# A change to a kernel

A Trainium2 kernel in raw Bass. Each change is traced through the code before it is run; then its result is given, and at the end why.

## The inputs

From the reference program:

~~~python
kernel_name = 'mk_gnn_resnorm_d2_gnn_r32_424d79'
~~~

The reference program's inputs, by name, type and shape:

~~~text
x: float32 [3125, 128]
src: int32 [100000]
dst: int32 [100000]
edge_type_9: int32 [100000]
L0_gnn_W_msg: float32 [128, 128]
L0_gnn_b_msg: float32 [128]
L0_gnn_edge_embed: float32 [9, 128]
L0_gnn_W_ih: float32 [384, 128]
L0_gnn_W_hh: float32 [384, 128]
L0_gnn_b_ih: float32 [384]
L0_gnn_b_hh: float32 [384]
L1_gnn_w_self1: float32 [128, 256]
L1_gnn_w_neigh1: float32 [128, 256]
L1_gnn_b1: float32 [256]
L1_gnn_w_self2: float32 [256, 128]
L1_gnn_w_neigh2: float32 [256, 128]
L1_gnn_b2: float32 [128]
~~~

## The kernel

This version passes the check below. Parts that the changes do not touch are left out, as marked.

~~~python
import concourse.bass as bass
from concourse import mybir
from contextlib import ExitStack
N, E, F, H2, NTYPE = 3125, 100000, 128, 256, 9
P = 128
TILES = -(-N // P)
LAST = N - (TILES - 1) * P
LASTW = 64
DW = (TILES - 1) * P + LASTW
CHUNKS = -(-E // P)
FULL = E // P
TAIL = E - FULL * P
U = 6
V = U // 2
SHARES = ((0, 1, 2), (3, 4, 5), (6, 7))
LEAST = len(SHARES)
assert CHUNKS < 1 << 10 and -(-CHUNKS // U) < 1 << 8 and TILES * -(-CHUNKS // U) < 1 << 12
LAG = 3
DIVIDE = -(-(1 << 16) // U)
assert all(n * DIVIDE >> 16 == n // U for n in range(CHUNKS + U)) and (CHUNKS + U) * DIVIDE < 1 << 24
CP = CHUNKS + LEAST * U
DIGITS, GROUPS, BITS = 8, 3, 3
MAIN = GROUPS * P
# ... lines 24 to 35 stand in the diff
    fp32, bf16, fp16 = mybir.dt.float32, mybir.dt.bfloat16, mybir.dt.float16
# ... lines 37 to 39 left out
    ds = bass.ds
    ctx = ExitStack()
    top = [nc.sbuf_base + (-nc.sbuf_base) % 32]
# ... lines 43 to 47 left out
    def place(region, name, shape, dt):
        t = nc.alloc_sbuf_tensor_at(name, shape, dt, offset=region[0])
        region[0] += nbytes(shape, dt)
        return t
    def region(size):
        at = top[0]
        top[0] += size + (-size) % 32
        return at
    def sb(name, shape, dt):
        return place(top, name, shape, dt)
    part_bytes = TILES * PARTS * F * 2
    AT_at = region(TILES * DW * 2)
    AT = place([AT_at], "AT", [P, TILES, DW], bf16)
    A_at, B_at, W_at = region(part_bytes), region(part_bytes), region(CP * NTYPE * 2 + TURNED * 4 + 64)
# ... lines 62 to 95 stand in the diff
    Cn = sb("Cn", [P, 4 * (NC + 1), NTYPE], fp32)
    c_stage = sb("c_stage", [P, 4, NTYPE], fp32)
    count = sb("count", [P, TILES, DIGITS], fp32)
    ident = sb("ident", [P, P], fp32)
    ones = sb("ones", [P, P], fp32)
    before = sb("before", [TILES, TILES], fp32)
# ... lines 102 to 105 left out
    shifted = sb("shifted", [1, 2 * 32], i32)
    entries = sb("entries", [1, 32], i32)
    verdict = sb("verdict", [P, 1], fp32)
# ... lines 109 to 121 stand in the diff
    b1_s = sb("b1_s", [F, 2], fp32)
    b2_b = sb("b2_b", [P, F], fp32)
    stats = sb("stats", [P, 4, 6], fp32)
    meanvar = sb("meanvar", [P, 4, 2], fp32)
# ... lines 126 to 132 stand in the diff
    g_src = place(r, "g_src", [P, CP], i32)
    g_dst_i = place(r, "g_dst_i", [P, CP], i32)
# ... lines 135 to 139 left out
    g_sum = place(r, "g_sum", [P, 4 * (NC + 1), F], fp32)
    g_stage = place(r, "g_stage", [P, 4, F], fp32)
    assert r[0] <= A_at
    with ctx:
        PS = ctx.enter_context(nc.psum_tensor("PS", [P, 8, 512], fp32))
        sems = {}
        def sem(name):
# ... lines 147 to 159 stand in the diff
            lo = (entry & 1023).with_bounds(min_val=0, max_val=CHUNKS - 1)
            nb = ((entry >> 10) & 255).with_bounds(min_val=LEAST, max_val=-(-CHUNKS // U))
            st = (entry >> 18).with_bounds(min_val=0, max_val=TILES * -(-CHUNKS // U))
            return lo, nb, st
        def settle(eng, name):
            eng.sem_inc(sem(name), 1)
        def by_twos(q, start, end):
            return q.with_bounds(min_val=start, max_val=end - 2 + (end - start) % 2)
# ... lines 168 to 171 left out
        def general_rows(dve, v, general):
            def call(n):
                with dve.If(general):
# ... lines 175 to 182 left out
                    with dve.Fori(0, CHUNKS) as c:
                        dve.wait_ge(sem("g_used"), c + n * CHUNKS)
                        v.tensor_scalar(g_onehot[:, :], g_iota[:, :], g_dst[:, ds(c, 1)], None, ALU.is_equal).then_inc(sem("g_onehot_set"), 1)
                        if n == 0:
                            v.tensor_scalar(g_rows[:, 0:NTYPE], g_iota[:, 0:NTYPE], g_typ[:, ds(c, 1)], None, ALU.is_equal).then_inc(sem("g_types_set"), 1)
                        else:
                            v.tensor_copy(g_idx[:, :], g_src[:, ds(c, 1)]).then_inc(sem("g_idx_set"), 1)
                with dve.Else():
# ... lines 191 to 197 stand in the diff
            return is_general(eng)
        @block.sync
        def _(sp):
# ... lines 201 to 205 left out
            sp.dma_start(first_i[:, 0:FULL], dst_c[0:1, :].partition_broadcast(TILES)).then_inc(sem("ends_in"), 16)
            sp.dma_start(first_i[:, FULL:CHUNKS], dst_t[0:1, :].partition_broadcast(TILES)).then_inc(sem("ends_in"), 16)
# ... lines 208 to 218 stand in the diff
                for ti, m, t in ((g_dst_i, dst_c, dst_t), (g_src, src_c, src_t), (g_typ_i, typ_c, typ_t)):
                    sp.dma_start(ti[:, 0:FULL], m).then_inc(sem("g_edges_in"), 16)
# ... lines 221 to 240 stand in the diff
                    at, tile_rows = dram[ds(q * 512, LASTW), :], sl[0:LASTW, 0:F]
                else:
                    at = dram[ds(q * 512, 512), :].rearrange("(t p) f -> p t f", p=P)
                    tile_rows = sl[:, :].rearrange("p (t f) -> p t f", f=F)
                to, of = (at, tile_rows) if store else (tile_rows, at)
                sp.dma_start(to, of).then_inc(sem(name), 16)
# ... lines 247 to 288 left out
        def _(pool):
# ... lines 290 to 301 left out
            g.memset(ident[:, :], 0.0).then_inc(sem("filled"), 1)
# ... lines 303 to 305 left out
            g.affine_select(out=ident[:, :], in_=ident[:, :], compare_op=ALU.not_equal, fill=1.0,
                            base=0, pattern=[[-1, P]], channel_multiplier=1).then_inc(sem("consts"), 1)
# ... lines 308 to 313 stand in the diff
            with pool.Fori(1, TILES, 2) as t:
                t = by_twos(t, 1, TILES)
                for n in range(2):
                    if n == 0:
                        _, _, st = tile_entry(pool, t)
                        pool.wait_ge(sem("D_set"), st * 2)
                        tile_iota(t + 1, 0)
                    else:
# ... lines 322 to 334 stand in the diff
                g.memset(g_sum[:, TILES:, :], 0.0)
# ... lines 336 to 339 left out
            def gather(call, table_dram):
# ... lines 341 to 346 left out
                with pool.Else():
# ... lines 348 to 362 stand in the diff
                pool.wait_ge(sem("p1_x1_out"), 16 * (NC + 1))
            with pool.Else():
# ... lines 365 to 375 left out
        def _(dve):
# ... lines 377 to 416 left out
            dve.wait_ge(sem("edges_set"), 1)
# ... lines 418 to 424 stand in the diff
            def one_hots(c0, k, par, between_halves=lambda: None):
                for h in range(2):
# ... lines 427 to 429 left out
                    dve.wait_ge(sem("items_done"), k * U + V * (h + 1))
# ... lines 431 to 433 left out
                    for u in range(h * V, h * V + V):
                        v.tensor_scalar(S[:, u, :], iota_h[:, :], src_col[:, ds(c0 + u, 1)], src_w[:, ds(c0 + u, 1)],
                                        ALU.is_equal, ALU.mult).then_inc(sem("S_set"), 1)
            def edge_rows(t, par, between):
                lo, nb, st = tile_entry(dve, t)
                dve.wait_ge(sem("iota_t_set"), t + 1)
                for i in range(LEAST - 1):
                    one_hots(first_chunk(lo, i), st + i, par, lambda: between(i))
# ... lines 442 to 473 stand in the diff
            then(v.tensor_scalar(flag[:, 0:1], PS[0:1, 7, 0:1], float(E), None, ALU.not_equal))
            v.tensor_copy(flag_i[:, 0:1], flag[:, 0:1]).then_inc(sem("flag_set"), 1)
            general = is_general_after_flag(dve)
# ... lines 477 to 483 left out
            def inverse_degrees(q, w):
                if not isinstance(q, int) or q > 0:
                    dve.wait_ge(sem("p2_deg_sum"), q)
                    dve.wait_ge(sem("p2_low"), q - 1)
# ... lines 488 to 514 stand in the diff
                ins.then_inc(sem(f"{name}_norm"), 1)
                dve.wait_ge(sem(f"{name}_norm"), 3 * q + 1)
                dve.wait_ge(sem(done), q)
                settle(dve, "dve_settled")
                for n in range(k):
                    ins = v.bn_aggr(meanvar[0:rows, n, :], stats[0:rows, n, :])
                ins.then_inc(sem(f"{name}_norm"), 1)
                dve.wait_ge(sem(f"{name}_sd"), q + 1)
                v.reciprocal(rstd[0:rows, 0:k], sd[0:rows, 0:k]).then_inc(sem(f"{name}_norm"), 1)
                dve.wait_ge(sem(f"{name}_norm"), 3 * q + 3)
                for n in range(k):
# ... lines 526 to 534 stand in the diff
            dve.wait_ge(sem("p1_low"), NC + 1)
# ... lines 536 to 593 left out
        def _(pe):
            mm = nc.tensor.matmul
# ... lines 596 to 598 left out
            mm(PS[0:1, 6, 32:32 + TILES], tcol[:, 5:6], ident[0:TILES, 0:TILES], start=True, stop=True)
            mm(PS[0:1, 6, 64:64 + TILES], tcol[:, 5:6], before[:, :], start=True, stop=True).then_inc(sem("table_rows"), 1)
# ... lines 601 to 612 stand in the diff
                        pe.wait_ge(sem("S_set"), k * U + (u + 1))
                        if u % V == 0:
                            pe.wait_ge(sem("D_set"), k * 2 + (u // V + 1))
# ... lines 616 to 622 stand in the diff
                    pe.wait_ge(sem("packedT_in"), t)
                for g in range(GROUPS + 1):
                    ins = nc.tensor.transpose(PS[:, 4, g * P:(g + 1) * P], packed[:, g * P:(g + 1) * P], ident[:, :])
# ... lines 626 to 653 stand in the diff
                    per = 4 * F // width * width if n else 512
# ... lines 655 to 676 left out
            def agg_staged(name, q, w, bank=0):
                pe.wait_ge(sem(f"{name}_sum_staged"), q + 1)
                for n in range(-(-w // P)):
                    rows = min(P, w - n * P)
                    ins = nc.tensor.transpose(PS[:, bank, n * P:n * P + rows], g_stage[0:rows, n, :], ident[0:rows, 0:rows])
                ins.then_inc(sem(f"{name}_agg"), 1)
            def agg_share(name, parts, q, w, share):
                with pe.If(general):
                    if share == 2:
                        agg_staged(name, q, w)
# ... lines 687 to 693 stand in the diff
                    if share == 2:
                        ins.then_inc(sem(f"{name}_agg"), 1)
                pe.nop()
            def turn_types(name, q, w):
                pe.wait_ge(sem(f"{name}_types_staged"), q + 1)
                for n in range(-(-w // P)):
# ... lines 700 to 750 stand in the diff
                with pe.Else():
                    for j in range(j0, j1):
# ... lines 753 to 775 stand in the diff
            def chunk_inputs(q, w):
                bank = 2 if isinstance(q, int) and q == 0 else 1
# ... lines 778 to 812 left out
            pe.wait_ge(sem("p1_low"), NC + 1)
# ... lines 814 to 887 left out
        def _(act):
            a = nc.scalar
            def packed_out(t, par):
                act.wait_ge(sem("tiles_summed"), t + 1)
# ... lines 892 to 894 left out
            def packedT_in(t):
                act.wait_ge(sem("turned"), t + 1)
                act.wait_ge(sem("digits_taken"), t * DIGITS)
                a.activation(packedT[:, :], PS[:, 4, :], ACT.Copy).then_inc(sem("packedT_in"), 1)
            def store_digits(t, w, some=range(DIGITS)):
                for f in some:
                    act.wait_ge(sem("digits_taken"), t * DIGITS + f + 1)
                    at, n = plane(f)
# ... lines 903 to 908 stand in the diff
                    for share in SHARES:
                        store_digits(t - LAG, P, share)
                if not isinstance(t, int) or t >= 1:
                    packed_out(t - 1, par)
# ... lines 913 to 930 stand in the diff
            packedT_in(TILES - 1)
            store_digits(TILES - 1, LASTW)
            general = is_general_after_flag(act)
# ... lines 934 to 950 left out
            def sqrt_var(name, q, rows, k):
                act.wait_ge(sem(f"{name}_norm"), 3 * q + 2)
                a.activation(sd[0:rows, 0:k], meanvar[0:rows, 0:k, 1:2].rearrange("p t a -> p (t a)"), ACT.Sqrt, bias=eps[0:rows, :]).then_inc(sem(f"{name}_sd"), 1)
            def high_parts(name, target, full, rest, q, last):
                rows, k = (LASTW, 1) if last else (P, 4)
                if last:
                    act.wait_ge(sem("x1p_zeroed" if name == "p1" else "xp_zeroed"), 1)
                a.activation(target[0:rows, ds(4 * q, k), 0, :], full[0:rows, 0:k * F].rearrange("p (t f) -> p t f", f=F), ACT.Copy).then_inc(sem(f"{name}_hi"), 1)
                act.wait_ge(sem(f"{name}_rest"), q + 1)
                a.activation(target[0:rows, ds(4 * q, k), 1, :], rest[0:rows, 0:k * F].rearrange("p (t f) -> p t f", f=F), ACT.Copy).then_inc(sem(f"{name}_mid"), 1)
            def stage_types(name, q):
                a.activation(c_stage[:, :, :], Cn[:, ds(4 * q, 4), :], ACT.Copy).then_inc(sem(f"{name}_types_staged"), 1)
            def stage_sums(name, q):
                settle(act, "act_settled")
                with act.If(general):
# ... lines 966 to 1006 stand in the diff
                act.wait_ge(sem("p2_x1T"), q + 1)
                act.wait_ge(sem("p2_h_sum"), 2 * q)
                a.activation(slot[3][:, 0:w], PS[:, 2 if isinstance(q, int) and q == 0 else 1, 0:w], ACT.Copy).then_inc(sem("p2_x1c"), 1)
# ... lines 1010 to 1064 left out
~~~

## The check

Each version is built for the chip and then run in the instruction-level simulator with its race detector on. The run must end, and the outputs must be finite and agree with the reference within bounds. A version can fail by a data race, a semaphore race, a deadlock, NaN or inf, wrong values, a read of memory that it has not written, or a refusal by the build. The simulator fills memory that was never written with NaN and refuses most reads of bytes that still belong to an earlier tile. The race detector takes semaphore waits and drains, with what follows from them, as order. Queue order serves between TensorE's matmuls and transposes, except in the row-tile case below; on another engine it does not order a compute instruction's write after an earlier compute instruction's read, whatever the distance. It also counts as data races, when nothing orders them, two engines on one PSUM bank and 32-partition quadrant, reads included; two matmuls from different row tiles of one tiling mode into one bank and quadrant; and two Pool instructions in which different Q7 cores both read or both write the same 16 partitions, the cores being counted from each operand's start partition. A wait on an engine's compute instruction covers its earlier compute instructions. Most reads of SBUF or PSUM bytes last written under another tensor's name are refused, padding included.

## Change 1, to the kernel above

~~~diff
--- before.py
+++ after.py
@@ -24,12 +24,16 @@
 assert DIGITS * BITS <= 24 and DIGITS * GROUPS == TILES - 1
 SPAN = MAIN + (LAST + -LAST % 4)
 TURNED = MAIN + P
-PLANES = TURNED + (DIGITS - 1) * MAIN
+RING = 4
+PLANES = TURNED + (RING - 1) * MAIN
 PAD_DST = 4000
 CENTER = N // 2
 NC = TILES // 4
 PARTS = 3
-CUTS = {"early": (0, 14, 22, TILES), "p1": (0, 7, 12, TILES), "p2": (0, 9, 18, TILES)}
+CUTS = (0, 9, 18, TILES)
+EARLY = 4
+EARLY_BANKS = (2, 3, 5, 6)
+EARLY_CUTS = (0, 7, 13, 19, TILES)
 SCRATCH = 2048
 def graph_kernel(nc, x, xT, dst_c, dst_t, src_c, src_t, typ_c, typ_t, wmsgT, bmsg, embed, wihT, whhT,
                  bgate, wself1, wneigh1, b1, wself2, wneigh2, b2, x1_dram, y_dram, res_dram, out):
@@ -62,34 +66,35 @@
     r = [A_at]
     digits = place(r, "digits", [P, PLANES], i32)
     packedT = place(r, "packedT", [P, TURNED], i32)
+    S = place(r, "S", [P, U, SPAN], bf16)
     D = place(r, "D", [P, U, P], bf16)
-    bmsg_b, emb_s = (place(r, n, [NTYPE, F], fp32) for n in ("bmsg_b", "emb_s"))
+    dst2 = place(r, "dst2", [P, CP, 2], fp16)
     assert r[0] <= A_at + part_bytes
-    r = [A_at]
+    sums_at = A_at + part_bytes - 5 * 2048
+    assert all(sums_at + 2048 * (q - 1) >= A_at + 4 * PARTS * F * 2 * q for q in range(1, 6))
+    sums = [place([sums_at + 2048 * n], f"sums_{n + 1}", [P, 512], fp32) for n in range(5)]
+    late_x = {n: place([at], f"x_{n}", [P, 512], fp32) for n, at in ((1, sums_at - 2048), (3, sums_at + 2048), (5, B_at))}
+    r = [AT_at]
     raw_dst, raw_src, raw_typ = (place(r, n, [P, CP], i32) for n in ("raw_dst", "raw_src", "raw_typ"))
     first_i = place(r, "first_i", [TILES, CHUNKS], i32)
     last_i = place(r, "last_i", [TILES, CHUNKS], i32)
-    r = [AT_at]
     src_high = place(r, "src_high", [P, CP], i32)
     src_low = place(r, "src_low", [P, CP], i32)
     src_digit = place(r, "src_digit", [P, CP], i32)
     typ_h = place(r, "typ_h", [P, CP], fp16)
     passed = place(r, "passed", [TILES, CHUNKS], bf16)
-    r = [B_at]
-    dst2 = place(r, "dst2", [P, CP, 2], fp16)
-    src_col = place(r, "src_col", [P, CP], fp32)
-    src_w = place(r, "src_w", [P, CP], fp32)
-    S = place(r, "S", [P, U, SPAN], bf16)
-    assert r[0] <= B_at + part_bytes
+    bmsg_b, emb_s = (place(r, n, [NTYPE, F], fp32) for n in ("bmsg_b", "emb_s"))
+    xstage = place(r, "xstage", [P, TILES, F], fp32)
     r = [W_at]
     T = place(r, "T", [P, NTYPE, CP], bf16)
     packed = place(r, "packed", [P, TURNED], fp32)
     x1p = place([A_at], "x1p", [P, TILES, PARTS, F], bf16)
     xp = place([B_at], "xp", [P, TILES, PARTS, F], bf16)
-    xstage = place([W_at], "xstage", [P, TILES, F], fp32)
     slot = [place([W_at + 2048 * k], f"slot{k}", [P, 512], fp32) for k in range(8)]
     assert W_at + 8 * 2048 <= top[0]
+    iota_at = top[0]
     iota_h = sb("iota_h", [P, SPAN], fp16)
+    sums.append(place([iota_at], "sums_6", [P, LASTW], fp32))
     tile_off = sb("tile_off", [P, TILES + 1], fp32)
     iota_t = sb("iota_t", [P, 2, P], fp16)
     zero = sb("zero", [P, P], bf16)
@@ -109,13 +114,19 @@
     flag = sb("flag", [1, 4], fp32)
     flag_i = sb("flag_i", [1, 4], i32)
     ideg = sb("ideg", [P, TILES], fp32)
-    wmsg_s = sb("wmsg_s", [F, F], fp32)
-    wih_s = sb("wih_s", [F, 3, F], fp32)
-    whh_s = sb("whh_s", [F, 3, F], fp32)
-    ws1 = sb("ws1", [F, 2, F], fp32)
-    wn1 = sb("wn1", [F, 2, F], fp32)
-    ws2 = sb("ws2", [F, 2, F], fp32)
-    wn2 = sb("wn2", [F, 2, F], fp32)
+    Z_at = region(15 * F * 4)
+    r = [Z_at]
+    wmsg_s = place(r, "wmsg_s", [F, F], fp32)
+    wih_s = place(r, "wih_s", [F, 3, F], fp32)
+    whh_s = place(r, "whh_s", [F, 3, F], fp32)
+    ws1 = place(r, "ws1", [F, 2, F], fp32)
+    wn1 = place(r, "wn1", [F, 2, F], fp32)
+    ws2 = place(r, "ws2", [F, 2, F], fp32)
+    wn2 = place(r, "wn2", [F, 2, F], fp32)
+    r = [Z_at]
+    src_col = place(r, "src_col", [P, CP], fp32)
+    src_w = place(r, "src_w", [P, CP], fp32)
+    assert r[0] <= Z_at + 15 * F * 4
     emb_b = sb("emb_b", [NTYPE, F], fp32)
     gate_b = sb("gate_b", [F, 6], fp32)
     rz_b = sb("rz_b", [F, 2], fp32)
@@ -126,7 +137,7 @@
     sd = sb("sd", [P, 4], fp32)
     rstd = sb("rstd", [P, 4], fp32)
     eps = sb("eps", [P, 1], fp32)
-    print('TOP', top[0], nc.sbuf_usable_end)
+    assert top[0] <= nc.sbuf_usable_end, (top[0], nc.sbuf_usable_end)
     r = [AT_at]
     g_iota = place(r, "g_iota", [P, TILES * P], fp32)
     g_onehot = place(r, "g_onehot", [P, TILES * P], fp32)
@@ -147,13 +158,14 @@
             if name not in sems:
                 sems[name] = ctx.enter_context(nc.semaphore(name))
             return sems[name]
-        weights = [(wmsg_s[:, :], wmsgT), (wih_s[:, :, :], wihT.rearrange("k (g m) -> k g m", g=3)),
+        matrices = [(wmsg_s[:, :], wmsgT), (wih_s[:, :, :], wihT.rearrange("k (g m) -> k g m", g=3)),
                    (whh_s[:, :, :], whhT.rearrange("k (g m) -> k g m", g=3)),
                    (ws1[:, :, :], wself1.rearrange("k (g m) -> k g m", g=2)),
                    (wn1[:, :, :], wneigh1.rearrange("k (g m) -> k g m", g=2)),
                    (ws2[:, :, :], wself2.rearrange("(g k) m -> k g m", g=2)),
                    (wn2[:, :, :], wneigh2.rearrange("(g k) m -> k g m", g=2)),
-                   (emb_s[:, :], embed), (bmsg_b[:, :], bmsg.partition_broadcast(NTYPE)),
+                   ]
+        weights = [(emb_s[:, :], embed), (bmsg_b[:, :], bmsg.partition_broadcast(NTYPE)),
                    (gate_b[:, :], bgate), (b1_s[:, :], b1), (b2_b[:, :], b2.partition_broadcast(P))]
         def tile_entry(eng, t):
             entry = eng.value_load(entries[0:1, ds(t, 1)], min_val=0, max_val=(1 << 30) - 1)
@@ -191,7 +203,14 @@
                     dve.nop()
             return call
         def plane(f):
-            return (TURNED + (f - 1) * MAIN, MAIN) if f else (0, TURNED)
+            at = f % RING
+            return (TURNED + (at - 1) * MAIN if at else 0, MAIN if f else TURNED)
+        def s_at(q):
+            return sums[q - 1] if q else slot[0]
+        def x_at(q):
+            return late_x[q] if q % 2 else slot[2]
+        def sizes(q):
+            return (512, P, 4) if q < NC else (LASTW, LASTW, 1)
         block = ctx.enter_context(nc.Block())
         def is_general_after_flag(eng):
             eng.wait_ge(sem("flag_set"), 1)
@@ -208,11 +227,13 @@
             sp.dma_start(last_i[:, 0:FULL], dst_c[P - 1:P, :].partition_broadcast(TILES)).then_inc(sem("ends_in"), 16)
             for to, of in weights:
                 sp.dma_start(to, of).then_inc(sem("weights_in"), 16)
-            sp.wait_ge(sem("tiles_summed"), TILES)
             for c in range(NC):
                 sp.dma_start(xstage[:, 4 * c:4 * c + 4, :],
                              x[512 * c:512 * c + 512, :].rearrange("(t p) f -> p t f", p=P)).then_inc(sem(f"x_in{c}"), 16)
             sp.dma_start(xstage[0:LAST, TILES - 1, :], x[(TILES - 1) * P:N, :]).then_inc(sem(f"x_in{NC}"), 16)
+            sp.wait_ge(sem("tiles_summed"), TILES)
+            for to, of in matrices:
+                sp.dma_start(to, of).then_inc(sem("matrices_in"), 16)
             general = is_general_after_flag(sp)
             with sp.If(general):
                 sp.wait_ge(sem("g_pads_set"), 1)
@@ -221,20 +242,30 @@
                     sp.dma_start(ti[0:TAIL, FULL:FULL + 1], t).then_inc(sem("g_edges_in"), 16)
             with sp.Else():
                 sp.nop()
-            def pass1(q, w, cols, rows):
-                if not isinstance(q, int) or q > 0:
-                    sp.wait_ge(sem("p1_y"), q)
-                sp.dma_start(slot[2][:, 0:cols], xT[:, ds(q * 512, cols)]).then_inc(sem("p1_xT_in"), 16)
+            def x_load(q):
+                if q == 1:
+                    sp.wait_ge(sem("digits_stored"), (TILES + 1) * DIGITS)
+                elif q == 3:
+                    sp.wait_ge(sem("p1_m_sum"), 3)
+                elif q == 5:
+                    sp.wait_ge(sem("late_out"), 2)
+                elif q:
+                    sp.wait_ge(sem("p1_y"), q - 1)
+                cols = min(512, N - q * 512)
+                sp.dma_start(x_at(q)[:, 0:cols], xT[:, q * 512:q * 512 + cols]).then_inc(sem("p1_xT_in"), 16)
+            def x1_store(q):
                 sp.wait_ge(sem("p1_x1"), q + 1)
-                if rows == P:
-                    sp.dma_start(x1_dram[ds(q * 512, 512), :].rearrange("(t p) f -> p t f", p=P),
-                                 slot[5][:, :].rearrange("p (t f) -> p t f", f=F)).then_inc(sem("p1_x1_out"), 16)
+                if q < NC:
+                    sp.dma_start(x1_dram[q * 512:q * 512 + 512, :].rearrange("(t p) f -> p t f", p=P),
+                                 slot[6][:, :].rearrange("p (t f) -> p t f", f=F)).then_inc(sem("p1_x1_out"), 16)
                 else:
-                    sp.dma_start(x1_dram[ds(q * 512, LASTW), :], slot[5][0:LASTW, 0:F]).then_inc(sem("p1_x1_out"), 16)
-            sp.wait_ge(sem("x_split"), NC + 1)
-            with sp.Fori(0, NC) as q:
-                pass1(q, 512, 512, P)
-            pass1(NC, LASTW, LAST, LASTW)
+                    sp.dma_start(x1_dram[q * 512:q * 512 + LASTW, :], slot[6][0:LASTW, 0:F]).then_inc(sem("p1_x1_out"), 16)
+            x_load(0)
+            x_load(1)
+            for q in range(NC + 1):
+                if q + 2 <= NC:
+                    x_load(q + 2)
+                x1_store(q)
             sp.wait_ge(sem("p1_x1_out"), 16 * (NC + 1))
             def rows_dma(dram, sl, q, last, store, name):
                 if last:
@@ -308,6 +339,7 @@
             def tile_iota(t, par):
                 g.tensor_tensor(iota_t[:, par, :], iota_h[:, 0:P], tile_off[:, ds(t, 1)].to_broadcast([P, P]), ALU.add).then_inc(sem("iota_t_set"), 1)
             g.memset(packed[:, SPAN:], 0.0)
+            g.memset(xp[:, TILES - 1, :, :], 0.0).then_inc(sem("xp_zeroed"), 1)
             tile_iota(0, 0)
             tile_iota(1, 1)
             pool.wait_ge(sem("entries_set"), 1)
@@ -322,13 +354,9 @@
                         _, _, st = tile_entry(pool, t + 1)
                         pool.wait_ge(sem("D_set"), st * 2)
                         tile_iota(t + 2, 1)
-            pool.wait_ge(sem("tiles_summed"), TILES)
-            g.memset(xp[:, TILES - 1, :, :], 0.0).then_inc(sem("xp_zeroed"), 1)
-            pool.wait_ge(sem("digits_stored"), (TILES + 1) * DIGITS)
-            g.memset(x1p[:, TILES - 1, :, :], 0.0).then_inc(sem("x1p_zeroed"), 1)
             general = is_general_after_flag(pool)
             with pool.If(general):
-                pool.wait_ge(sem("early_sums"), 1)
+                pool.wait_ge(sem("early_agg"), EARLY + 1)
                 g.memset(g_dst_i[:, FULL:CP], PAD_DST)
                 g.memset(g_src[:, FULL:CP], 0)
                 g.memset(g_typ_i[:, FULL:CP], 0)
@@ -348,15 +376,19 @@
                     pool.nop()
             def low_parts(name, target, q, last):
                 rows, k = (LASTW, 1) if last else (P, 4)
-                full = slot[5 if name == "p1" else 4][0:rows, 0:k * F].rearrange("p (t f) -> p t f", f=F)
-                rest = slot[6 if name == "p1" else 7][0:rows, 0:k * F].rearrange("p (t f) -> p t f", f=F)
+                full = slot[6 if name == "p1" else 4][0:rows, 0:k * F].rearrange("p (t f) -> p t f", f=F)
+                rest = slot[0 if name == "p1" else 7][0:rows, 0:k * F].rearrange("p (t f) -> p t f", f=F)
                 hi, mid, low = (target[0:rows, ds(4 * q, k), n, :] for n in range(PARTS))
                 pool.wait_ge(sem(f"{name}_hi"), q + 1)
                 g.tensor_tensor(rest, full, hi, ALU.subtract).then_inc(sem(f"{name}_rest"), 1)
                 pool.wait_ge(sem(f"{name}_mid"), q + 1)
                 g.tensor_tensor(low, rest, mid, ALU.subtract).then_inc(sem(f"{name}_low"), 1)
             gather(1, x)
-            with pool.Fori(0, NC) as q:
+            with pool.Fori(0, NC - 2) as q:
+                low_parts("p1", x1p, q, False)
+            pool.wait_ge(sem("p1_m_sum"), NC)
+            g.memset(x1p[:, TILES - 1, :, :], 0.0).then_inc(sem("x1p_zeroed"), 1)
+            for q in (NC - 2, NC - 1):
                 low_parts("p1", x1p, q, False)
             low_parts("p1", x1p, NC, True)
             with pool.If(general):
@@ -418,7 +450,7 @@
             def take_digits(t, some):
                 dve.wait_ge(sem("packedT_in"), t + 1)
                 for f in some:
-                    dve.wait_ge(sem("digits_stored"), t * DIGITS + (f + 1))
+                    dve.wait_ge(sem("digits_stored"), t * DIGITS + (f + 1 + DIGITS - RING))
                     at, n = plane(f)
                     v.tensor_scalar(digits[:, at:at + n], packedT[:, 0:n], BITS * f, (1 << BITS) - 1, ALU.logical_shift_right,
                                     ALU.bitwise_and).then_inc(sem("digits_taken"), 1)
@@ -442,32 +474,36 @@
                 between(LEAST - 1)
                 with dve.Fori(LEAST - 1, nb) as i:
                     one_hots(first_chunk(lo, i), st + i, par)
-            for t in range(LAG):
-                edge_rows(t, t % 2, lambda i: None)
-            with dve.Fori(LAG, TILES, 2) as t:
-                t = by_twos(t, LAG, TILES)
-                for n in range(2):
-                    edge_rows(t + n, (LAG + n) % 2, lambda i: take_digits(t + n - LAG, SHARES[i]))
             def x_rest(c):
                 dve.wait_ge(sem("x_hi"), c + 1)
                 rows, k = (P, 4) if c < NC else (LAST, 1)
                 staged = xstage[0:rows, 4 * c:4 * c + k, :]
                 v.tensor_tensor(staged, staged, xp[0:rows, 4 * c:4 * c + k, 0, :], ALU.subtract).then_inc(sem("x_rest"), 1)
-            x_rest(0)
-            for c in range(NC + 1):
+            def x_low(c):
+                dve.wait_ge(sem("x_mid"), c + 1)
                 rows, k = (P, 4) if c < NC else (LAST, 1)
-                if c < NC:
-                    x_rest(c + 1)
-                else:
-                    dve.wait_ge(sem("xp_zeroed"), 1)
-                rest = xstage[0:rows, 4 * c:4 * c + k, :]
                 mid, low = (xp[0:rows, 4 * c:4 * c + k, n, :] for n in (1, 2))
-                dve.wait_ge(sem("x_rest"), c + 1)
-                v.tensor_copy(mid, rest).then_inc(sem("x_mid"), 1)
-                dve.wait_ge(sem("x_mid"), c + 1)
-                v.tensor_tensor(low, rest, mid, ALU.subtract).then_inc(sem("x_split"), 1)
-            for t in range(TILES - LAG, TILES):
-                take_digits(t, range(DIGITS))
+                v.tensor_tensor(low, xstage[0:rows, 4 * c:4 * c + k, :], mid, ALU.subtract).then_inc(sem("x_split"), 1)
+            def split_x(t, i):
+                for c in ((0, 1), (2, 3), (4, 5, NC))[i] if t else ():
+                    (x_rest if t == 1 else x_low)(c)
+            for t in range(LAG):
+                edge_rows(t, t % 2, lambda i: split_x(t, i))
+            with dve.Fori(LAG, TILES, 2) as t:
+                t = by_twos(t, LAG, TILES)
+                for n in range(2):
+                    edge_rows(t + n, (LAG + n) % 2, lambda i: take_digits(t + n - LAG, SHARES[i]))
+            def sum_out(q):
+                dve.wait_ge(sem("early_agg"), q + 1)
+                bank = EARLY_BANKS[q] if q < EARLY else 0
+                v.tensor_copy(s_at(q)[:, :], PS[:, bank, :]).then_inc(sem("sums_out"), 1)
+            take_digits(TILES - 3, range(DIGITS))
+            dve.wait_ge(sem("tiles_summed"), TILES)
+            for q in range(EARLY):
+                sum_out(q)
+            take_digits(TILES - 2, range(DIGITS))
+            take_digits(TILES - 1, range(DIGITS))
+            sum_out(EARLY)
             dve.wait_ge(sem("digits_stored"), (TILES + 1) * DIGITS)
             v.tensor_reduce(verdict[:, :], count[:, :, :], AX.XY, ALU.add).then_inc(sem("verdict_set"), 1)
             dve.wait_ge(sem("verdict_sum"), 1)
@@ -488,27 +524,36 @@
                 for n in range(-(-w // P)):
                     ins = v.tensor_copy(slot[7][:, n * P:(n + 1) * P], ideg[:, ds(4 * q + n, 1)].to_broadcast([P, P]))
                 ins.then_inc(sem("p2_deg_rows"), 1)
-            def pass1(q, w, last):
-                rows, k = (LASTW, 1) if last else (P, 4)
-                sT, mT, x_, rr, zz, tt, nn = (slot[n][:, 0:w] for n in range(7))
+            def message_copy(q):
+                w = sizes(q)[0]
                 dve.wait_ge(sem("p1_m_sum"), q + 1)
-                v.tensor_copy(mT, PS[:, 3, 0:w]).then_inc(sem("p1_m"), 1)
+                dve.wait_ge(sem("p1_gates"), q)
+                v.tensor_copy(slot[1][:, 0:w], PS[:, 3, 0:w]).then_inc(sem("p1_m"), 1)
+            def new_input(q):
+                w = sizes(q)[0]
+                rr, tt = slot[3][:, 0:w], slot[5][:, 0:w]
                 dve.wait_ge(sem("p1_gates"), q + 1)
                 dve.wait_ge(sem("p1_r"), q + 1)
-                dve.wait_ge(sem("p1_x1_out"), 16 * q)
-                dve.wait_ge(sem("p1_low"), q)
+                dve.wait_ge(sem("p1_y"), q)
                 v.scalar_tensor_tensor(out=tt, in0=PS[:, 7, 0:w], scalar=gate_b[:, 5:6], in1=rr, op0=ALU.add, op1=ALU.mult).then_inc(sem("p1_t"), 1)
                 dve.wait_ge(sem("p1_t"), 2 * q + 1)
                 v.tensor_tensor(tt, tt, PS[:, 6, 0:w], ALU.add).then_inc(sem("p1_t"), 1)
+            def residual_rows(q):
+                w = sizes(q)[0]
+                x_, nn, zz, tt = (n[:, 0:w] for n in (x_at(q), slot[3], slot[4], slot[5]))
                 dve.wait_ge(sem("p1_n"), q + 1)
-                v.tensor_tensor(rr, x_, nn, ALU.subtract).then_inc(sem("p1_e"), 1)
-                v.tensor_tensor(tt, x_, nn, ALU.add).then_inc(sem("p1_e"), 1)
+                v.tensor_tensor(tt, x_, nn, ALU.subtract).then_inc(sem("p1_e"), 1)
                 dve.wait_ge(sem("p1_e"), 3 * q + 1)
-                v.tensor_tensor(zz, zz, rr, ALU.mult).then_inc(sem("p1_e"), 1)
+                v.tensor_tensor(nn, x_, nn, ALU.add).then_inc(sem("p1_e"), 1)
+                v.tensor_tensor(zz, zz, tt, ALU.mult).then_inc(sem("p1_e"), 1)
                 dve.wait_ge(sem("p1_e"), 3 * q + 3)
-                v.tensor_tensor(zz, zz, tt, ALU.add).then_inc(sem("p1_y"), 1)
+                v.tensor_tensor(zz, zz, nn, ALU.add).then_inc(sem("p1_y"), 1)
+            def pass1_norm(q):
+                _, rows, k = sizes(q)
                 dve.wait_ge(sem("p1_yT"), q + 1)
-                norm("p1", q, rows, k, lambda n: PS[0:rows, 3, n * F:(n + 1) * F], slot[5], "p1_x1")
+                dve.wait_ge(sem("p1_x1_out"), 16 * q)
+                dve.wait_ge(sem("p1_low"), q)
+                norm("p1", q, rows, k, lambda n: PS[0:rows, 0, n * F:(n + 1) * F], slot[6], "p1_x1")
             def norm(name, q, rows, k, row_of, to, done, par=None):
                 for n in range(k):
                     ins = v.bn_stats(stats[0:rows, n, :], row_of(n))
@@ -526,9 +571,15 @@
                     ins = v.tensor_scalar(to[0:rows, n * F:(n + 1) * F], row_of(n), meanvar[0:rows, n, 0:1],
                                           rstd[0:rows, n:n + 1], ALU.subtract, ALU.mult)
                 ins.then_inc(sem(done), 1)
-            with dve.Fori(0, NC) as q:
-                pass1(q, 512, False)
-            pass1(NC, LASTW, True)
+            message_copy(0)
+            for q in range(NC + 1):
+                new_input(q)
+                if q < NC:
+                    message_copy(q + 1)
+                if q:
+                    pass1_norm(q - 1)
+                residual_rows(q)
+            pass1_norm(NC)
             inverse_degrees(0, 512)
             dve.wait_ge(sem("p1_x1"), NC + 1)
             dve.wait_ge(sem("p1_hi"), NC + 1)
@@ -601,12 +652,28 @@
             mm(PS[:, 7, 0:16], zero[:, :], zero[:, 0:16], start=True, stop=True).then_inc(sem("items_done"), U)
             zeros = zero[:, 0:1].to_broadcast([P, 512])
             zeros_b = zero[:, 0:1].to_broadcast([P, SPAN + NTYPE])
+            def early_sum(q, j0, j1):
+                pe.wait_ge(sem("digits_stored"), (4 * q + 5) * DIGITS)
+                if j0 == 0:
+                    pe.wait_ge(sem("x_split"), NC + 1)
+                bank = EARLY_BANKS[q] if q < EARLY else 0
+                for j in range(j0, j1):
+                    for s in range(PARTS):
+                        ins = mm(PS[:, bank, :], xp[:, j, s, :], AT[:, j, q * 512:q * 512 + 512],
+                                 start=(j == 0 and s == 0), stop=(j == TILES - 1 and s == PARTS - 1))
+                if j1 == TILES:
+                    ins.then_inc(sem("early_agg"), 1)
+            def early_piece(t, n):
+                q, r = divmod(t - LAG - 4, 4)
+                if 0 <= q < EARLY:
+                    j0, j1 = EARLY_CUTS[r:r + 2]
+                    early_sum(q, j0 + (j1 - j0) * n // LEAST, j0 + (j1 - j0) * (n + 1) // LEAST)
             def count_tile(t, par):
                 lo, nb, st = tile_entry(pe, t)
-                if not isinstance(t, int) or t >= 2:
+                if t >= 2:
                     pe.wait_ge(sem("packed_out"), t - 1)
                 mm(PS[:, par, 0:SPAN + NTYPE], zero[:, :], zeros_b, start=True, stop=False)
-                with pe.Fori(0, nb) as i:
+                def batch(i):
                     k = st + i
                     c0 = first_chunk(lo, i)
                     for u in range(U):
@@ -616,7 +683,13 @@
                         rows = D[:, u, :]
                         mm(PS[:, par, 0:SPAN], rows, S[:, u, :], start=False, stop=False)
                         mm(PS[:, par, SPAN:SPAN + NTYPE], rows, T[:, :, ds(c0 + u, 1)].rearrange("p k a -> p (k a)"), start=False, stop=False).then_inc(sem("items_done"), 1)
+                for i in range(LEAST - 1):
+                    batch(i)
+                    early_piece(t, i)
+                with pe.Fori(LEAST - 1, nb) as i:
+                    batch(i)
                 mm(PS[:, par, 0:SPAN + NTYPE], zero[:, :], zeros_b, start=False, stop=True).then_inc(sem("tiles_summed"), 1)
+                early_piece(t, LEAST - 1)
             def turn_tile(t):
                 pe.wait_ge(sem("packed_out"), t + 1)
                 if not isinstance(t, int) or t > 0:
@@ -626,28 +699,15 @@
                 ins.then_inc(sem("turned"), 1)
             pe.wait_ge(sem("entries_set"), 1)
             count_tile(0, 0)
-            with pe.Fori(1, TILES, 2) as t:
-                t = by_twos(t, 1, TILES)
-                count_tile(t, 1)
+            for t in range(1, TILES):
+                count_tile(t, t % 2)
                 turn_tile(t - 1)
-                count_tile(t + 1, 0)
-                turn_tile(t)
-            def early_share(share):
-                for j in range(CUTS["early"][share], CUTS["early"][share + 1]):
-                    if j % 4 == 0:
-                        pe.wait_ge(sem("x_split"), j // 4 + 1)
-                    for s in range(PARTS):
-                        ins = mm(PS[:, 0, :], xp[:, j, s, :], AT[:, j, 0:512],
-                                 start=(j == 0 and s == 0), stop=(j == TILES - 1 and s == PARTS - 1))
-                return ins
             pe.wait_ge(sem("packed_out"), TILES)
-            pe.wait_ge(sem("digits_stored"), (4 + 1) * DIGITS)
-            early_share(0)
+            early_sum(EARLY, 0, 8)
             turn_tile(TILES - 1)
-            early_share(1)
+            early_sum(EARLY, 8, TILES)
             pe.wait_ge(sem("verdict_set"), 1)
             mm(PS[0:1, 7, 0:1], ones[:, 0:1], verdict[:, :], start=True, stop=True).then_inc(sem("verdict_sum"), 1)
-            early_share(2).then_inc(sem("early_sums"), 1)
             general = is_general_after_flag(pe)
             def general_sum(n, width):
                 with pe.If(general):
@@ -687,7 +747,7 @@
                     else:
                         pe.nop()
                 with pe.Else():
-                    for j in range(CUTS[name][share], CUTS[name][share + 1]):
+                    for j in range(CUTS[share], CUTS[share + 1]):
                         for s in range(PARTS):
                             ins = mm(PS[:, 0, 0:w], parts[:, j, s, :], AT[:, j, ds(q * 512, w)],
                                      start=(j == 0 and s == 0), stop=(j == TILES - 1 and s == PARTS - 1))
@@ -700,51 +760,76 @@
                     rows = min(P, w - n * P)
                     ins = nc.tensor.transpose(PS[0:NTYPE, 2, n * P:n * P + rows], c_stage[0:rows, n, :], ident[0:rows, 0:rows])
                 ins.then_inc(sem(f"{name}_typeT"), 1)
-            def messages(q, w):
-                pe.wait_ge(sem("p1_s"), q + 1)
+            def messages(q):
+                w = sizes(q)[0]
                 pe.wait_ge(sem("p1_c"), q + 1)
-                pe.wait_ge(sem("p1_x1"), q)
-                mm(PS[:, 3, 0:w], wmsg_s[:, :], slot[0][:, 0:w], start=True, stop=False)
+                if q >= 5:
+                    pe.wait_ge(sem("late_out"), 2)
+                if q:
+                    pe.wait_ge(sem("p1_m"), q)
+                mm(PS[:, 3, 0:w], wmsg_s[:, :], s_at(q)[:, 0:w], start=True, stop=False)
                 mm(PS[:, 3, 0:w], emb_b[:, :], slot[7][0:NTYPE, 0:w], start=False, stop=True).then_inc(sem("p1_m_sum"), 1)
-            def gates(q, w):
+            def gates(q):
+                w = sizes(q)[0]
                 pe.wait_ge(sem("p1_m"), q + 1)
                 pe.wait_ge(sem("p1_xT_in"), 16 * (q + 1))
-                m, x_ = slot[1][:, 0:w], slot[2][:, 0:w]
+                if q:
+                    pe.wait_ge(sem("p1_z"), q)
+                    pe.wait_ge(sem("p1_t"), 2 * q)
+                m, x_ = slot[1][:, 0:w], x_at(q)[:, 0:w]
                 for g in range(2):
                     mm(PS[:, 4 + g, 0:w], wih_s[:, g, :], m, start=True, stop=False)
                     mm(PS[:, 4 + g, 0:w], whh_s[:, g, :], x_, start=False, stop=True)
                 mm(PS[:, 7, 0:w], whh_s[:, 2, :], x_, start=True, stop=True)
                 mm(PS[:, 6, 0:w], wih_s[:, 2, :], m, start=True, stop=True).then_inc(sem("p1_gates"), 1)
-            def rows_back(q, w):
+            def rows_back(q):
+                w = sizes(q)[0]
                 pe.wait_ge(sem("p1_y"), q + 1)
+                pe.wait_ge(sem("p1_x1"), q)
                 for n in range(-(-w // P)):
                     rows = min(P, w - n * P)
-                    ins = nc.tensor.transpose(PS[0:rows, 3, n * P:(n + 1) * P], slot[4][:, n * P:n * P + rows], ident[:, :])
+                    ins = nc.tensor.transpose(PS[0:rows, 0, n * P:(n + 1) * P], slot[4][:, n * P:n * P + rows], ident[:, :])
                 ins.then_inc(sem("p1_yT"), 1)
+            def late_sum(q, j0, j1):
+                w = sizes(q)[0]
+                if q == NC - 1 and j0 == 0:
+                    pe.wait_ge(sem("late_out"), 1)
+                with pe.If(general):
+                    if j1 == TILES:
+                        pe.sem_inc(sem("late_agg"), 1)
+                    else:
+                        pe.nop()
+                with pe.Else():
+                    for j in range(j0, j1):
+                        for s in range(PARTS):
+                            ins = mm(PS[:, 1, 0:w], xp[:, j, s, :], AT[:, j, q * 512:q * 512 + w],
+                                     start=(j == 0 and s == 0), stop=(j == TILES - 1 and s == PARTS - 1))
+                    if j1 == TILES:
+                        ins.then_inc(sem("late_agg"), 1)
+                pe.nop()
             def agg(name, parts, q, w, between):
-                if name == "p1":
-                    pe.wait_ge(sem("p1_s"), q)
-                elif not isinstance(q, int) or q > 1:
+                if not isinstance(q, int) or q > 1:
                     pe.wait_ge(sem("p2_n"), q)
                 for share in range(3):
                     agg_share(name, parts, q, w, share)
                     between[share]()
             pe.wait_ge(sem("digits_stored"), (TILES + 1) * DIGITS)
             pe.wait_ge(sem("types_ready"), 1)
-            turn_types("p1", 0, 512)
+            pe.wait_ge(sem("sums_out"), EARLY + 1)
             with pe.If(general):
-                agg_staged("p1", 0, 512)
+                for q in range(NC + 1):
+                    w = sizes(q)[0]
+                    if q >= 2:
+                        pe.wait_ge(sem("g_filled"), q - 1)
+                    for n in range(-(-w // P)):
+                        rows = min(P, w - n * P)
+                        ins = nc.tensor.transpose(PS[:, q % 2, n * P:n * P + rows], g_sum[0:rows, 4 * q + n, :], ident[0:rows, 0:rows])
+                    ins.then_inc(sem("g_turned"), 1)
+                pe.wait_ge(sem("g_filled"), NC + 1)
             with pe.Else():
-                mm(PS[:, 1, 0:16], zero[:, :], zero[:, 0:16], start=True, stop=True).then_inc(sem("p1_agg"), 1)
-            pe.nop()
-            def p1_step(q, w, wprev):
-                agg("p1", xp, q, w, [lambda: messages(q - 1, wprev), lambda: gates(q - 1, wprev),
-                                     lambda: rows_back(q - 1, wprev)])
-                pe.wait_ge(sem("p1_c"), q)
-                turn_types("p1", q, w)
-            with pe.Fori(1, NC) as q:
-                p1_step(q, 512, 512)
+                pe.nop()
             def p2_first(j0, j1):
+                pe.wait_ge(sem("late_out"), 2)
                 pe.wait_ge(sem("p1_low"), -(-j1 // 4))
                 with pe.If(general):
                     pe.nop()
@@ -753,23 +838,29 @@
                         for s in range(PARTS):
                             mm(PS[:, 1, :], x1p[:, j, s, :], AT[:, j, 0:512], start=(j == 0 and s == 0), stop=False)
                 pe.nop()
-            def messages_first():
-                p2_first(0, 5)
-                messages(NC - 1, 512)
-                p2_first(5, 6)
-            def gates_first():
-                gates(NC - 1, 512)
-                p2_first(6, 13)
-            agg("p1", xp, NC, LASTW, [messages_first, gates_first, lambda: None])
-            pe.wait_ge(sem("p1_c"), NC)
-            turn_types("p1", NC, LASTW)
-            rows_back(NC - 1, 512)
-            p2_first(13, 18)
-            messages(NC, LASTW)
-            p2_first(18, 19)
-            gates(NC, LASTW)
-            p2_first(19, 20)
-            rows_back(NC, LASTW)
+            fills = {0: (lambda: late_sum(NC, 0, TILES), lambda: late_sum(NC - 1, 0, 4)),
+                     1: (lambda: late_sum(NC - 1, 4, 9), lambda: late_sum(NC - 1, 9, 13)),
+                     2: (lambda: late_sum(NC - 1, 13, 18), lambda: late_sum(NC - 1, 18, 22)),
+                     3: (lambda: late_sum(NC - 1, 22, TILES), lambda: p2_first(0, 4)),
+                     4: (lambda: p2_first(4, 8), lambda: p2_first(8, 10)),
+                     5: (lambda: p2_first(10, 12), lambda: p2_first(12, 15)),
+                     6: (lambda: p2_first(15, 18), lambda: p2_first(18, 20))}
+            pe.wait_ge(sem("matrices_in"), 16 * len(matrices))
+            turn_types("p1", 0, 512)
+            pe.wait_ge(sem("p1_c"), 1)
+            turn_types("p1", 1, 512)
+            messages(0)
+            gates(0)
+            for q in range(NC + 1):
+                fills[q][0]()
+                if q < NC:
+                    messages(q + 1)
+                if q + 2 <= NC:
+                    turn_types("p1", q + 2, sizes(q + 2)[0])
+                fills[q][1]()
+                if q < NC:
+                    gates(q + 1)
+                rows_back(q)
             p2_first(20, TILES - 1)
             pe.wait_ge(sem("p1_done"), 1)
             general_sum(2, F)
@@ -903,6 +994,12 @@
                     a.activation(AT[:, f:f + n // P * DIGITS - DIGITS + 1:DIGITS, ds(t * P, w)],
                                  digits[:, at:at + n].rearrange("p (g m) -> p g m", m=P)[:, :, 0:w], ACT.Copy,
                                  accum_out=count[:, ds(t, 1), f:f + 1].rearrange("p a b -> p (a b)")).then_inc(sem("digits_stored"), 1)
+            for c in range(NC + 1):
+                rows, k = (P, 4) if c < NC else (LAST, 1)
+                act.wait_ge(sem(f"x_in{c}"), 16)
+                if c == NC:
+                    act.wait_ge(sem("xp_zeroed"), 1)
+                a.activation(xp[0:rows, 4 * c:4 * c + k, 0, :], xstage[0:rows, 4 * c:4 * c + k, :], ACT.Copy).then_inc(sem("x_hi"), 1)
             act.sem_inc(sem("digits_stored"), DIGITS)
             def tile_steps(t, par):
                 if not isinstance(t, int) or t >= LAG:
@@ -913,18 +1010,18 @@
                 if not isinstance(t, int) or t >= 2:
                     packedT_in(t - 2)
             for t in range(LAG):
+                if t == 2:
+                    for c in range(NC + 1):
+                        rows, k = (P, 4) if c < NC else (LAST, 1)
+                        act.wait_ge(sem("x_rest"), c + 1)
+                        a.activation(xp[0:rows, 4 * c:4 * c + k, 1, :], xstage[0:rows, 4 * c:4 * c + k, :], ACT.Copy).then_inc(sem("x_mid"), 1)
                 tile_steps(t, (t - 1) % 2)
+            act.wait_ge(sem("x_split"), NC + 1)
             with act.Fori(LAG, TILES, 2) as t:
                 t = by_twos(t, LAG, TILES)
                 for n in range(2):
                     tile_steps(t + n, n)
             packed_out(TILES - 1, (TILES - 1) % 2)
-            for c in range(NC + 1):
-                rows, k = (P, 4) if c < NC else (LAST, 1)
-                act.wait_ge(sem(f"x_in{c}"), 16)
-                if c == NC:
-                    act.wait_ge(sem("xp_zeroed"), 1)
-                a.activation(xp[0:rows, 4 * c:4 * c + k, 0, :], xstage[0:rows, 4 * c:4 * c + k, :], ACT.Copy).then_inc(sem("x_hi"), 1)
             store_digits(TILES - 3, P)
             packedT_in(TILES - 2)
             store_digits(TILES - 2, P)
@@ -966,41 +1063,57 @@
                     a.activation(g_stage[:, :, :], g_sum[:, ds(4 * q, 4), :], ACT.Copy).then_inc(sem(f"{name}_sum_staged"), 1)
                 with act.Else():
                     act.nop()
-            def sums_out(q, w):
-                act.wait_ge(sem("p1_agg"), q + 1)
+            def types_out(q):
+                w = sizes(q)[0]
+                act.wait_ge(sem("p1_typeT"), q + 1)
                 act.wait_ge(sem("p1_m_sum"), q)
-                a.activation(slot[0][:, 0:w], PS[:, 0, 0:w], ACT.Copy).then_inc(sem("p1_s"), 1)
-                act.wait_ge(sem("p1_typeT"), q + 1)
-                if not isinstance(q, int) or q < NC:
-                    stage_sums("p1", q + 1)
-                    stage_types("p1", q + 1)
                 a.activation(slot[7][0:NTYPE, 0:w], PS[0:NTYPE, 2, 0:w], ACT.Copy).then_inc(sem("p1_c"), 1)
-            def gate_functions(q, w):
+            def late_out(n, q):
+                w = sizes(q)[0]
+                act.wait_ge(sem("late_agg"), n)
+                with act.If(general):
+                    act.sem_inc(sem("late_out"), 1)
+                with act.Else():
+                    a.activation(s_at(q)[:, 0:w], PS[:, 1, 0:w], ACT.Copy).then_inc(sem("late_out"), 1)
+            def gate_functions(q):
+                w = sizes(q)[0]
                 act.wait_ge(sem("p1_gates"), q + 1)
                 act.wait_ge(sem("p1_y"), q)
                 a.activation(slot[3][:, 0:w], PS[:, 4, 0:w], ACT.Sigmoid, bias=rz_b[:, 0:1]).then_inc(sem("p1_r"), 1)
                 act.wait_ge(sem("p1_yT"), q)
-                a.activation(slot[4][:, 0:w], PS[:, 5, 0:w], ACT.Sigmoid, bias=rz_b[:, 1:2])
+                a.activation(slot[4][:, 0:w], PS[:, 5, 0:w], ACT.Sigmoid, bias=rz_b[:, 1:2]).then_inc(sem("p1_z"), 1)
                 act.wait_ge(sem("p1_t"), 2 * q + 2)
-                act.wait_ge(sem("p1_low"), q)
-                a.activation(slot[6][:, 0:w], slot[5][:, 0:w], ACT.Tanh, bias=gate_b[:, 2:3]).then_inc(sem("p1_n"), 1)
-            def normed(q, last):
-                sqrt_var("p1", q, LASTW if last else P, 1 if last else 4)
+                a.activation(slot[3][:, 0:w], slot[5][:, 0:w], ACT.Tanh, bias=gate_b[:, 2:3]).then_inc(sem("p1_n"), 1)
+            def normed(q):
+                _, rows, k = sizes(q)
+                sqrt_var("p1", q, rows, k)
                 act.wait_ge(sem("p1_x1"), q + 1)
-                high_parts("p1", x1p, slot[5], slot[6], q, last)
-            act.wait_ge(sem("x_split"), NC + 1)
-            stage_sums("p1", 0)
+                high_parts("p1", x1p, slot[6], slot[0], q, q == NC)
+            with act.If(general):
+                for q in range(NC + 1):
+                    w = sizes(q)[0]
+                    act.wait_ge(sem("g_turned"), q + 1)
+                    a.activation(s_at(q)[:, 0:w], PS[:, q % 2, 0:w], ACT.Copy).then_inc(sem("g_filled"), 1)
+            with act.Else():
+                act.nop()
             stage_types("p1", 0)
-            sums_out(0, 512)
-            with act.Fori(1, NC) as q:
-                gate_functions(q - 1, 512)
-                sums_out(q, 512)
-                normed(q - 1, False)
-            gate_functions(NC - 1, 512)
-            sums_out(NC, LASTW)
-            normed(NC - 1, False)
-            gate_functions(NC, LASTW)
-            normed(NC, True)
+            types_out(0)
+            stage_types("p1", 1)
+            types_out(1)
+            stage_types("p1", 2)
+            for q in range(NC + 1):
+                gate_functions(q)
+                if q == 0:
+                    late_out(1, NC)
+                if q == 3:
+                    late_out(2, NC - 1)
+                if q + 2 <= NC:
+                    types_out(q + 2)
+                if q + 3 <= NC:
+                    stage_types("p1", q + 3)
+                if q:
+                    normed(q - 1)
+            normed(NC)
             act.wait_ge(sem("p1_done"), 1)
             general_out(2)
             def inputs_out(q, w):
~~~

### Trace

1. Hunks in order.
- Constants: `RING = 4` digit planes, new `CUTS`, `EARLY`, `EARLY_BANKS`, `EARLY_CUTS`.
- Space: S and dst2 go to A; raw arrays and xstage go to AT; src_col and src_w go to Z under the matrices; `sums_1..6` and `x_1, x_3, x_5` are new aliases.
- Lists: `weights` is split, with new semaphore `matrices_in`; helpers `plane`, `s_at`, `x_at`, `sizes`.
- SP: early xstage loads, matrices after `tiles_summed`, `x_load` two chunks ahead, `x1_store` from slot 6.
- Pool: `xp` memset early, `x1p` memset after `p1_m_sum` 6.
- DVE: ring wait, split of x inside tiles 1 and 2, `sum_out`, reordered pass 1.
- PE: early sums in banks 2, 3, 5, 6, 0; late sums in bank 1; pass 1 unrolled, `rows_back` in bank 0.
- ACT: x parts in the tile loop, `late_out`, `types_out`, `gate_functions`, `normed`.

2. Space in A. N=3125 gives TILES=25, LAST=53, SPAN=440, CP=800, part_bytes=19200. The digits take 6656 bytes, packedT 2048, S 5280, D 1536, dst2 3200: 18720 in all, which fits. Z holds 7680 bytes and src_col plus src_w need 6400. In AT, xstage spans 29664 to 42464 of 156800.

3. Can stored digits overwrite xstage? ACT's first `store_digits` comes in `tile_steps(LAG)`, behind `act.wait_ge(sem("x_split"), NC + 1)`. That line closes it. The uses of `emb_s` and `raw_*` are in left-out lines, so nothing is claimed about them.

4. Ring. For global digit g=8t+f, `take_digits` waits for g+5. The semaphore starts with 8, so g-3 real stores are needed, which is digit g-4 stored: the old holder of that slot. `plane(4)` is (0, 384) and `plane(7)` is (1280, 384), ending at 1664. Correct.

5. Does the split of x deadlock? ACT at t=2 waits for seven `x_rest`. DVE issues those during tile 1, before that tile's dynamic loop. Tile 1 on PE needs no `packed_out`. DVE's `x_low` in tile 2 needs only `x_mid`, which ACT emits before `tile_steps(2)`. No cycle.

6. Early sums. At t=7, q=0 waits for 40, that is 32 real stores, tiles 0 to 3. ACT's `tile_steps(6)` stores tile 3, and DVE takes those digits in its tile 6. At t=19, q=3 needs tile 15, again t-4. Chunk 4 runs in bank 0 after `packed_out` reaches 25. Counts use banks 0 and 1 and turns use bank 4, so open accumulation groups never share a bank.

7. `sums_1` starts at A+8960 over S, and later ones cover D and dst2. `dve.wait_ge(sem("tiles_summed"), TILES)` covers PE's reads and, through `S_set` and `D_set`, DVE's. packedT ends at 8704, below sums_1. `x_1` at 6912 overlaps packedT, and its load waits for all 208 `digits_stored`, so the digits have been taken by then.

8. x1p chunk 3 covers 9216 to 12288 and meets `x_3` at 11008; it is written after `p1_x1` 4, behind `p1_y` 4, so x_3 has been read. The last x1p tile starts at 18432 inside sums_5, and the memset waits for `p1_m_sum` 6, so messages(5) has read it.

9. Pass 1 banks. Messages in bank 3 wait `p1_m`; gates wait `p1_z` and `p1_t`, which cover banks 4 to 7. `rows_back` in bank 0 waits `p1_x1`. `turn_types(q+2)` in bank 2 follows the `p1_c` q+2 wait of messages(q+1). `late_sum(NC-1, 0, 4)` waits `late_out` 1, which ACT gives after `gate_functions(0)`; that needs no rows_back(0). All ordered without a cycle.

10. SP loads ahead. `x_load(5)` waits `late_out` 2, given in ACT's q=3 after `gate_functions(3)`. PE's fills[3][0] needs only rows_back(2) before it, and stores 0 to 2 are already issued. `x_load(6)` waits `p1_y` 5, whose chain through norm(3) needs `p1_x1_out` 48, from stores 0 to 2. No deadlock.

11. Which increments can meet the waits on `p1_xT_in`? The removed `pass1` issued load q only after `p1_y` ≥ q, which implies that gates(q-1) had waited for load q-1. One load was in flight at a time. Now the code has
`x_load(0)` then `x_load(1)`,
each ending in `.then_inc(sem("p1_xT_in"), 16)`. `x_load(1)` waits only for `digits_stored` at 208. ACT, DVE and PE reach that without load 0, so load 0 may still be in flight when load 1 starts.

12. gates(0) has `pe.wait_ge(sem("p1_xT_in"), 16 * (q + 1))`, i.e. 16. Does anything put load 1 after that wait? No: SP tests nothing from PE's gates between the two. Does queue order finish load 0 first? The Trainium skill's DMA page says completion is not FIFO per issuing engine, and that two in-flight DMAs sharing one semaphore can pass a wait early, as each adds up to sixteen separate increments. So 16 may be a mix of both, with part of `slot[2]` not landed.

13. Does it repeat? `x_load(2)` waits `p1_y` 1, which proves gates(0) only. gates(1) waits for 32 while loads 1 and 2 may both be open. The same kernel gives its concurrent xstage loads separate semaphores, `x_in0` to `x_in6`, where intermediate completions are tested. `matrices_in` is tested only at its full total, so it is sound. `p1_x1_out` is also sound: norm(q) waits 16·q before `p1_x1` q+1 lets store q go.

14. Remaining DVE hazards. In `residual_rows`, `nn` is overwritten after `p1_e` 3q+1, and `zz` after both inputs are signalled. `new_input` waits `p1_y` q before reusing slot 5. Slot 0 as `rest` is used after messages(0). `sums_6` over iota_h is written after the flag, when all tiles are done. These close.

15. Weighing. Layout, banks and cycles hold on the printed lines. The remaining fault is the shared `p1_xT_in` with two loads in flight, met at gates(0). A detector that treats DMA completions as unordered would report a wait that different increments can meet, ahead of any data race on slot 2. The forecast is a semaphore race; the doubt is whether the checker regards two loads from one queue as ordered.

Verdict before the run: it fails with a semaphore race (chance of passing: 27 in 100).

### Result

The version failed with a semaphore race.

~~~text
SemaphoreRace: PE (I-9970) waits for semaphore $118 p1_xT_in >= 16, which can be met by SP (I-194) (incremented it to 16) and also by SP (I-196) (incremented it to 32): on hardware the wait may pass after either.
~~~

## Trying a fix

Steps 11 to 13 found this fault. PE I-9970 is the wait for 16 in gates(0); SP I-194 and I-196 are x_load(0) and x_load(1). One semaphore per parity of q keeps two loads in flight, and load q + 2 already follows gates(q) at every printed wait.

~~~diff
--- before.py
+++ after.py
@@ -253,5 +253,5 @@
                     sp.wait_ge(sem("p1_y"), q - 1)
                 cols = min(512, N - q * 512)
-                sp.dma_start(x_at(q)[:, 0:cols], xT[:, q * 512:q * 512 + cols]).then_inc(sem("p1_xT_in"), 16)
+                sp.dma_start(x_at(q)[:, 0:cols], xT[:, q * 512:q * 512 + cols]).then_inc(sem(f"p1_xT_in{q % 2}"), 16)
             def x1_store(q):
                 sp.wait_ge(sem("p1_x1"), q + 1)
@@ -773,5 +773,5 @@
                 w = sizes(q)[0]
                 pe.wait_ge(sem("p1_m"), q + 1)
-                pe.wait_ge(sem("p1_xT_in"), 16 * (q + 1))
+                pe.wait_ge(sem(f"p1_xT_in{q % 2}"), 16 * (q // 2 + 1))
                 if q:
                     pe.wait_ge(sem("p1_z"), q)
~~~

Even loads 2, 4 and 6 follow `p1_y` 1, 3 and 5; load 3 follows messages(2), which PE issues after gates(1), and load 5 follows `late_out` 2, after gates(3). So each increment a wait does not count comes after it. The counts reach 64 and 48, as gates(6) and gates(5) ask. One more semaphore is needed. A wait in a left-out line, or a hidden second fault, remains the risk; a pass is likelier. Chance of passing: 76 in 100.

The patched version failed with a data race.

~~~text
RaceCondition: Single-core race (core 0)
WRITE(sums_6_89) without proper synchronization with prior op READ(iota_h_88) which is Pool instruction #47, but this WRITE is only synchronized with Pool instructions through #46.
Prior Instruction I-400 :  PL TensorTensor out=[dt.float16@iota_t_91_set+128:[[256, 128], [1, 128]]] in=[dt.float16@iota_h_88_set:[[440, 128], [1, 128]], dt.float32@tile_off_90_set:R[Pool_tmp_405][[26, 128], [0, 128]]] op=AluOpType.add  update:S[iota_t_set]++1
Current Instruction I-13431 : ACT Activation out=[dt.float32@sums_6_89_set:[[64, 128], [1, 64]]] in=[dt.float32@PS_set+512:[[4096, 128], [1, 64]], 0, 1, 0] func=ActivationFunctionType.Copy  update:S[late_out]++1
~~~

### A second try, on top of the first

The `p1_xT_in` race is gone; a second fault now shows. Pool I-400, instruction #47, is a `tile_iota` reading `iota_h`; ACT I-13431 is `late_out(1, NC)` writing `sums_6`, which the change placed over `iota_h`. Two iotas precede the Pool loop and 24 run in it, the last for tile 25: 26 in all. DVE waits for `t + 1`, at most 25, so the 26th, whose result no tile uses, is ordered before nothing, and the cover ends at #46. Step 14 counted only tiles. ACT has to wait for `iota_t_set` at `TILES + 1`. The general branch writes the same `sums_6` through `s_at(NC)`, so one wait ahead of that branch serves both writers.

~~~diff
--- before.py
+++ after.py
@@ -1090,4 +1090,5 @@
                 act.wait_ge(sem("p1_x1"), q + 1)
                 high_parts("p1", x1p, slot[6], slot[0], q, q == NC)
+            act.wait_ge(sem("iota_t_set"), TILES + 1)
             with act.If(general):
                 for q in range(NC + 1):
~~~

The wait counts all 26 increments, so the last read of `iota_h` ends before either branch writes `sums_6`. Pool's last iota waits only for a `D_set` count that DVE reaches while building the tiles, so ACT cannot be held for ever. DVE's own reads are covered through `S_set` and PE. A further fault in the reused space of pass 1 could still appear, yet the printed overlaps check out, so a pass is likelier. Chance of passing: 71 in 100.

The patched version passed the check.

The last run confirms the wait on `iota_t_set` at 26, and neither reported race is left; the patched version was not run on a chip. It cures both faults and keeps two loads in flight. It gives up only ACT starting its pass 1 work, the general branch's copies or `stage_types("p1", 0)`, before Pool's last iota. "is ordered before nothing" is too wide: later `p1_rest` waits cover that read, but ACT meets them after `late_out(1, NC)`. No run tested the general branch's need alone.

## Why change 1 failed

The Trainium skill's DMA page gives the first rule: two DMAs in flight that share a semaphore can pass a wait early, because engines add their increments separately. In the passing kernel, `pass1` issued load q only after `p1_y` reached q, hence after PE's wait for load q-1. A chip could feed `gates(0)` a partly landed `slot[2]` (not run).

The second rule is that a compute instruction's write over bytes under a new name needs a wait or an explicit drain that covers their last read by an earlier compute instruction, even a read whose result nobody uses. Before the change `iota_h` shared its bytes with no other tensor, so the spare iota needed no cover.

The trace in hindsight. The forecast was right. Steps 11 and 12 decided it, and the message settles the doubt about two loads from one queue: they are not taken as ordered.

Step 14 is false: "`sums_6` over iota_h is written after the flag, when all tiles are done". Pool's last loop trip, t = 23, calls `tile_iota(t + 2, 1)` for tile 25, and the flag does not cover its read. Step 15 is false where it repeats this: the layout did not hold on the printed lines, and the shared `p1_xT_in` was not the only fault left. The first try's run reported this second race, which the semaphore race had hidden.

To carry over. When a change prefetches a DMA load earlier, check for every wait on its semaphore that a load which the wait does not count is ordered after the wait, or after the completion of the loads that it counts; otherwise give the loads separate semaphores, or test the shared one only at its full total. When it places a tensor over another, count every read of the old one, those made for a tile past the end included.
